# A change to a kernel

A Trainium2 kernel in raw Bass. Each change is traced through the code before it is run; then its result is given, and at the end why.

## The inputs

From the reference program:

~~~python
kernel_name = 'mk_decoder_preln_d1_seqx_r4_0e44dd'
~~~

The reference program's inputs, by name, type and shape:

~~~text
x: float32 [4, 512, 256]
ctx_768: float32 [4, 512, 192]
L0_attn_Wq: float32 [256, 256]
L0_attn_Wk: float32 [256, 256]
L0_attn_Wv: float32 [256, 256]
L0_attn_Wo: float32 [256, 256]
L0_attn_bo: float32 [256]
L0_xattn_Wq: float32 [256, 256]
L0_xattn_bq: float32 [256]
L0_xattn_Wkv: float32 [192, 512]
L0_xattn_bkv: float32 [512]
L0_xattn_Wo: float32 [256, 256]
L0_xattn_bo: float32 [256]
L0_ffn_gate_weight: float32 [8, 256]
L0_ffn_ln_gamma: float32 [256]
L0_ffn_ln_beta: float32 [256]
L0_ffn_wi: float32 [8, 256, 1024]
L0_ffn_wo: float32 [8, 1024, 256]
L0_ffn_conf_w1: float32 [128, 256]
L0_ffn_conf_b1: float32 [128]
L0_ffn_conf_w2: float32 [1, 128]
L0_ffn_conf_b2: float32 [1]
L0_ffn_comp_w: float32 [1, 256]
L0_ffn_comp_b: float32 [1]
~~~

## The kernel

This version passes the check below. Parts that the changes do not touch are left out, as marked.

~~~python
from contextlib import ExitStack
import concourse.bass as bass
from concourse import mybir
P = 128
F32 = mybir.dt.float32
F32R = mybir.dt.float32r
BF16 = mybir.dt.bfloat16
I32 = mybir.dt.int32
ALU = mybir.AluOpType
ACT = mybir.ActivationFunctionType
AX_X = mybir.AxisListType.X
B, S, D = 4, 512, 256
DC = 192
H, HD = 16, 16
E, I, CAP = 8, 1024, 512
N_TOK = B * S
T = S // P
C = D // P
CK = DC // 2
G, GH = 4, 4
IC = I // P
EPS = 1e-5
SCALE = HD ** -0.5
SLOTS = E * CAP
Q_PLACES = (0, 1, 0)
K_PLACES = (1, 2, 2)
PLACE_OF = {"q": (0, 1, 2), "k": (2, 1, 0)}
SROWS = HD * (3 + len(Q_PLACES))
NPB = 3
XROWS = SROWS + 2
C_PRE, C_MQ, C_MK, C_ID, C_REV, C_JUNK, C_COS, C_SIN = 0, 128, 256, 384, 512, 520, 524, 588
C_ALL = C_SIN + T * HD
SEGMENTS = [(a, 2 * pair + p) for pair in range(B // 2) for a in range(2) for p in range(2)]
JOBS = [(a, b, g) for a, b in SEGMENTS for g in range(G)]
SLOTS_OF_JOB = T * GH
AT_MAX, AT_MAX_MOVE = 19, 20
AT_EXP, AT_PV = 27, 31
AT_OT = AT_PV + SLOTS_OF_JOB + 2
AT_NORM = AT_OT + 1
N_SLOTS = SLOTS_OF_JOB * (len(JOBS) - 1) + AT_NORM + 1
N_S, N_E = 3, 2
PARTS_OF = {"lnx": 6, "lny": 6, "fin": 7, "xT": 2, "qk": 4, "v": 2, "rT": 5, "kc": 3, "vc": 2, "oT": 2, "o": 2, "yT": 2,
            "qc": 3, "tT": 2, "logit": 1, "rank": 1}
AHEAD = [(f, n) for f in (("lnx", 0), ("xT", 0), ("qk", 0), ("rT", 0), ("v", 0)) for n in range(PARTS_OF[f[0]])]
FILL = {}
def add_fills():
    def put(step, slot, f, every=1):
        for n in range(PARTS_OF[f[0]]):
            FILL.setdefault(min(step * SLOTS_OF_JOB + slot + n * every, N_SLOTS - 1), []).append((f, n))
# ... lines 50 to 78 left out
SPLIT_KINDS = ("rT", "kc", "qc")
NO_BANK = ("lnx", "lny", "fin")
S_USES = ([(h, tiles) for h in range(GH) for tiles in ((3,), (0, 2), (1,))],
          [(h, (q,)) for h in range(GH) for q in range(T)])
def at_slot(slot, stage):
    j, n = divmod(slot - stage, SLOTS_OF_JOB)
    return (JOBS[j], n) if 0 <= j < len(JOBS) else (None, n)
def job_at(slot, stage):
    j, n = at_slot(slot, stage)
    return j if n == 0 else None
def scores_at(slot):
    j, n = at_slot(slot, 0)
    return [(j, k) for k in range(n * len(S_USES[j[0]]) // SLOTS_OF_JOB, (n + 1) * len(S_USES[j[0]]) // SLOTS_OF_JOB)] if j else []
def values_at(slot):
    j, n = at_slot(slot, AT_PV)
    rate = SLOTS_OF_JOB / (SLOTS_OF_JOB - 2)
    return [(j, k) for k in range(int((n - 2) * rate), int((n - 1) * rate))] if j and n >= 2 else []
def walk():
    for f, n in AHEAD:
        yield ("fill", f, n)
    for slot in range(N_SLOTS):
        yield ("slot", slot)
        for f, n in FILL.get(slot, ()):
            yield ("fill", f, n)
# ... lines 103 to 129 left out
def build(nc, x, ctxT, consts, wqkv, wo, xwq, xwkv, xwo, bq, bk, rows5, gateT, wi, wo_e, out):
    cnt = Counts()
    spill = nc.dram_tensor("spill", [NPB, P, 3, S], BF16, kind="Internal")
    disp = nc.dram_tensor("disp", [SLOTS + N_TOK, D], F32, kind="Internal")
    ydram = nc.dram_tensor("ydram", [SLOTS, D], F32, kind="Internal")
    resid = nc.dram_tensor("resid", [B, S, D], F32, kind="Internal")
    with ExitStack() as stack:
        def sb(name, shape, dt=F32):
            return stack.enter_context(nc.sbuf_tensor(name, shape, dt))
        def sem(name):
            return stack.enter_context(nc.semaphore(name))
        def two(name):
            return [sem(name + "0"), sem(name + "1")]
        cst = sb("cst", [P, C_ALL - 3 * P])
        cosT = cst[:, C_COS - C_ID:C_COS - C_ID + T * HD].rearrange("p (t d) -> p t d", t=T)
        sinT = cst[:, C_SIN - C_ID:C_SIN - C_ID + T * HD].rearrange("p (t d) -> p t d", t=T)
        identf = cst[:, 0:P]
        cstb = sb("cstb", [P, 4 * P], BF16)
        prefb, maskqb, maskkb, identb = (cstb[:, n * P:(n + 1) * P] for n in range(4))
        onesb = sb("onesb", [P, P], BF16)
        wqkv_sb = sb("wqkv_sb", [P, C, 3 * D])
        wo_sb = [sb("wo_sb", [P, C, D]), sb("xwo_sb", [P, C, D])]
        xwq_sb = sb("xwq_sb", [P, C, D])
        xwkv_sb = sb("xwkv_sb", [CK, 2, 2 * D])
        bq_sb = sb("bq_sb", [P, C])
        bk_sb = sb("bk_sb", [P, C])
        rows_sb = sb("rows_sb", [P, 5, D])
        bo_sb = [rows_sb[:, 0, :], rows_sb[:, 1, :]]
        bv_sb, gam_sb, bet_sb = (rows_sb[:, n, :] for n in (2, 3, 4))
        gate_sb = sb("gate_sb", [P, C, E])
        xn = [sb("xn0", [P, T, D]), sb("xn1", [P, T, D])]
        tok = sb("tok", [P, T, D])
        xnT = sb("xnT", [P, C, S])
        ctx_sb = sb("ctx_sb", [CK, 2, S])
        rs = sb("rs", [P, 2, 2 * D])
        att = sb("att", [P, T, D])
        attT = sb("attT", [P, C, S])
        pv_sb = sb("pv_sb", [P, S])
        cst4 = pv_sb
        rem32 = sb("rem32", [P, 2, S])
        parts = sb("parts", [P, NPB, 3, S], BF16)
        rsum = sb("rsum", [P, 2, T, GH])
        mx = sb("mx", [P, 2, GH, T])
        nmx = sb("nmx", [P, 2, 2, GH * T], BF16)
        mrow = sb("mrow", [2 * GH * T, 2, P], BF16)
        stats = sb("stats", [P, T, 6])
        mv = sb("mv", [P, T, 2])
        scale2 = sb("scale2", [P, T])
        var2 = sb("var2", [P, 2, T])
        guess2 = sb("guess2", [P, 2, T])
# ... lines 180 to 193 left out
        with ExitStack() as attention:
            def sba(name, shape, dt=F32):
                return attention.enter_context(nc.sbuf_tensor(name, shape, dt))
            prob = sba("prob", [P, T, GH, S])
            qst = [sba(f"qst{p}", [P, H, S], BF16) for p in range(2)]
            kst = [sba(f"kst{p}", [P, H, S], BF16) for p in range(2)]
            V = [sba(f"v{p}", [P, T, H, 2 * HD]) for p in range(2)]
            xb = [sba(f"xb{n}", [P, T, D]) for n in range(3)]
            rot = sba("rot", [P, T, 2 * D])
        with ExitStack() as experts:
            def sbe(name, shape, dt=F32):
                return experts.enter_context(nc.sbuf_tensor(name, shape, dt))
            w_raw = sbe("w_raw", [P, 2, 2 * C * I])
            sbe("under_w_hi", [P, 2, 2 * C * I])
            h_all = sbe("h_all", [P, IC, CAP])
            sbe("under_h_hi", [P, IC, CAP])
            dsp = sbe("dsp", [P, 2, T, D])
            yb = sbe("yb", [P, 2, T, D])
        w_lo = sb("w_lo", [P, 2, 2 * C * I], F32R)
        w_hi = sb("w_hi", [P, 2, 2 * C * I], F32R)
        h_lo = sb("h_lo", [P, IC, CAP], F32R)
        h_hi = sb("h_hi", [P, IC, CAP], F32R)
        sb("under_rows", [P, 4, T, D])
        x_hi = sb("x_hi", [P, 2, C, CAP], F32R)
        x_lo = sb("x_lo", [P, 2, C, CAP], F32R)
        yg, rg = (k[:, :, :].rearrange("p h s -> p (h s)").bitcast(F32).rearrange("p (n d) -> p n d", n=B * T) for k in kst)
        def wi_of(w, par):
            return w[:, par, 0:C * I].rearrange("p (c d) -> p c d", c=C)
        def wo_of(w, par):
            return w[:, par, C * I:2 * C * I].rearrange("p (c d) -> p c d", c=IC)
        ps = stack.enter_context(nc.psum_tensor("ps", [P, 8, S], F32))
# ... lines 225 to 227 left out
        r_bank = [ps[:, n, :] for n in (6, 7)]
# ... lines 229 to 236 left out
        rot_ready = sem("rot_ready")
# ... lines 238 to 246 left out
        pv_full, pv_moved = sem("pv_full"), sem("pv_moved")
# ... lines 248 to 253 left out
        w_hi_ready, wi_lo_ready, wo_lo_ready, x_hi_ready, h_split = (sem(n) for n in ("w_hi_ready", "wi_lo_ready", "wo_lo_ready", "x_hi_ready", "h_split"))
        t_full, t_free, h_full, h_free, y_full, y_free = (sem(n) for n in ("t_full", "t_free", "h_full", "h_free", "y_full", "y_free"))
        d_wi, d_wo, d_dsp, d_y = two("d_wi"), two("d_wo"), two("d_dsp"), two("d_y")
# ... lines 257 to 259 left out
        def wait(eng, s, value):
            if value > 0:
                eng.wait_ge(s, value)
        def wait_credit(eng, s, value):
            eng.wait_ge(s, value + 1)
        def either_width(eng, e, body):
            tokens = eng.value_load(icount[0:1, bass.ds(e, 1)], min_val=0, max_val=N_TOK)
            with eng.If(tokens > CAP // 2):
                body(CAP)
            with eng.Else():
                body(CAP // 2)
        def weights_low(eng, par, n, ready):
            q = slice(n * I, (n + 1) * I)
            eng.tensor_tensor(w_lo[:, par, q], w_raw[:, par, q], w_hi[:, par, q].bitcast(F32), ALU.subtract).then_inc(ready, 1)
        def part(f, n, level):
            k_side = f[0] == "kc" or f[0] == "rT" and n % 2 == 1
            return parts[:, cnt.split[f + (n,)] % NPB, PLACE_OF["k" if k_side else "q"][level], :]
        def full(eng, name):
            n = cnt.ring[name]
            eng.wait_ge(ring_full[n % 2], n // 2 + 1)
        def bank(name):
            return r_bank[cnt.ring[name] % 2]
        def filled(ins, name):
            ins.then_inc(ring_full[cnt.ring[name] % 2], 1)
        def moved(eng, *names):
            for n in (0, 1):
                wait(eng, ring_moved[n], max([cnt.ring[name] // 2 + 1 for name in names if cnt.ring[name] % 2 == n], default=0))
        def ring_uses(n):
            return (len(cnt.ring) + 1 - n) // 2
        def moves(ins, name):
            ins.then_inc(ring_moved[cnt.ring[name] % 2], 1)
        def stack_full(a, b):
            return ((b // 2) * 2 + a + 1) * 16 * (1 + len(Q_PLACES))
        def max_rows_sent(j):
            a, b, g = j
            return ((b // 2) * 2 + a) * 32 + 32
        @block.sync
        def _(sp):
            def stack_places(f):
                p = f[1] % 2
                if f[0] == "rT":
                    return [(qst[p], d_q[p][0], 0, 0), (kst[p], d_k[p][0], 0, 0), (qst[p], d_q[p][1], 1, 0), (kst[p], d_k[p][1], 1, 0)]
                stk, sems = (kst[p], d_k[p]) if f[0] == "kc" else (qst[p], d_q[p])
                return [(stk, sems[c], c, 1) for c in range(C)]
            def load_wi(e, par):
                sp.dma_start(wi_of(w_raw, par), wi[e].rearrange("(c p) n -> p c n", p=P)).then_inc(d_wi[par], 16)
            def load_wo(e, par):
                sp.dma_start(wo_of(w_raw, par), wo_e[e].rearrange("(c p) n -> p c n", p=P)).then_inc(d_wo[par], 16)
            sent = []
            def stack_part(f, n):
                places = stack_places(f)
                if n < len(places):
                    k = cnt.split[f + (n,)]
                    sp.wait_ge(lo_ready, k + 1)
                    if k >= NPB:
                        sp.wait_ge(*sent[k - NPB])
                    sp.dma_start(spill[k % NPB], parts[:, k % NPB, :, :]).then_inc(d_spill[k % NPB], 16)
                if n > 0:
                    k = cnt.split[f + (n - 1,)]
                    stk, done, c, a = places[n - 1]
                    sp.wait_ge(d_spill[k % NPB], 16 * (k // NPB + 1))
                    sp.dma_start(stk[0:3 * HD, 8 * c:8 * c + 8, :], spill[k % NPB].rearrange("(h d) j n -> (d j) h n", h=8)).then_inc(done, 16)
                    for i, j in enumerate(Q_PLACES if stk in qst else K_PLACES):
                        sp.dma_start(stk[(3 + i) * HD:(4 + i) * HD, 8 * c:8 * c + 8, :],
                                     spill[k % NPB, :, j, :].rearrange("(h d) n -> d h n", h=8)).then_inc(done, 16)
                    sent.append((done, stack_full(a, f[1])))
            def max_job(j):
                a, b, g = j
                k = JOBS.index(j)
                moved(sp, ("max", j))
                for part in range(2):
                    sp.dma_start(qst[b % 2][SROWS + part:SROWS + part + 1, GH * g:GH * g + GH, :].rearrange("p h (t c) -> p (h t) c", c=P),
                                 mrow[16 * part:16 * part + 16, k % 2, :]).then_inc(d_max[b % 2][g], 16)
            def load_rows(b):
                sp.dma_start(xb[b % 3][:, :, :], x[b].rearrange("(t p) d -> p t d", p=P)).then_inc(d_x[b % 3], 16)
            def load_ctx(b):
                sp.dma_start(ctx_sb[:, :, :], ctxT[b].rearrange("(c p) n -> p c n", p=CK)).then_inc(d_ctx, 16)
            def fill(f, n):
                kind, b = f[0:2]
                if kind in SPLIT_KINDS:
                    stack_part(f, n)
                if f == ("oT", B - 1, 1) and n == 0:
                    sp.wait_ge(pv_full, len(JOBS))
                    for par in range(2):
                        load_wi(par, par)
                        load_wo(par, par)
                if kind == "vc" and n == 1 and b + 1 < B:
                    full(sp, ("vc", b, 1))
                    load_ctx(b + 1)
                if kind == "fin" and n == PARTS_OF["fin"] - 1:
                    sp.wait_ge(res_ready, b + 1)
                    sp.dma_start(resid[b].rearrange("(t p) d -> p t d", p=P), xn[b % 2][:, :, :]).then_inc(d_res[b % 2], 16)
                    if b + 3 < B:
                        load_rows(b + 3)
            load_rows(0)
            sp.dma_start(cst[:, :], consts[:, C_ID:C_ALL]).then_inc(d_cst, 16)
            sp.dma_start(cst4[:, :], consts[:, 0:4 * P]).then_inc(d_cst, 16)
            sp.dma_start(wqkv_sb[:, :, :], wqkv.rearrange("(c p) n -> p c n", p=P)).then_inc(d_wqkv, 16)
            load_rows(1)
            for dst, src in ((wo_sb[0], wo), (xwq_sb, xwq), (wo_sb[1], xwo), (gate_sb, gateT)):
                sp.dma_start(dst[:, :, :], src.rearrange("(c p) n -> p c n", p=P)).then_inc(d_w, 16)
            sp.dma_start(xwkv_sb[:, :, :], xwkv.rearrange("(c p) n -> p c n", p=CK)).then_inc(d_w, 16)
            sp.dma_start(bq_sb[:, :], bq).then_inc(d_w, 16)
            sp.dma_start(bk_sb[:, :], bk).then_inc(d_w, 16)
# ... lines 364 to 375 left out
            def load_slots(e, par):
                sp.dma_start(dsp[:, par, :, :], disp[bass.ds(e * CAP, CAP), :].rearrange("(t p) d -> p t d", p=P)).then_inc(d_dsp[par], 16)
            for n in (0, 1):
                sp.wait_ge(ring_full[n], ring_uses(n))
            sp.wait_ge(d_scat, B * T * 16)
            for par in range(2):
                load_slots(par, par)
            sp.wait_ge(t_full, C)
            load_slots(2, 0)
            with sp.Fori(0, E // 2) as u:
                for par in range(2):
                    sp.wait_ge(h_full, u * (2 * IC) + (par + 1) * IC)
                    load_wi((u * 2 + (par + 2)) % E, par)
                    sp.wait_ge(t_full, u * (2 * C) + (par + 2) * C)
                    load_slots((u * 2 + (par + 3)) % E, 1 - par)
                    sp.wait_ge(y_full, u * 4 + 2 * par + 2)
                    load_wo((u * 2 + (par + 2)) % E, par)
                    wait_credit(sp, y_free, u * 4 + 2 * par + 2)
                    sp.dma_start(ydram[bass.ds(u * (2 * CAP) + par * CAP, CAP), :].rearrange("(t p) d -> p t d", p=P),
                                 yb[:, par, :, :]).then_inc(d_y[par], 16)
            for par in range(2):
                wait_credit(sp, d_y[par], 8 * E)
            for b in range(B):
                sp.dma_start(rg[:, 4 * b:4 * b + 4, :], resid[b].rearrange("(t p) d -> p t d", p=P)).then_inc(d_rg, 16)
            for b in range(B):
                sp.wait_ge(o_ready, 4 * b + 4)
                sp.dma_start(out[b].rearrange("(t p) d -> p t d", p=P), rg[:, 4 * b:4 * b + 4, :]).then_inc(d_out, 16)
            sp.wait_ge(d_out, 16 * B)
            for par in range(2):
                sp.wait_ge(d_wi[par], 8 * E + 16)
                sp.wait_ge(d_wo[par], 8 * E + 16)
                sp.wait_ge(d_dsp[par], 8 * E + (32, 16)[par])
        @block.gpsimd
        def _(pool):
            pool.memset(onesb[:, :], 1.0).then_inc(c_ready, 1)
            pool.memset(count[:, :], 0.0).then_inc(c_ready, 1)
            pool.memset(tok[:, :, :], 0.0).then_inc(z_ready, 1)
            for v in V:
                pool.memset(v[:, :, :, HD:2 * HD], 1.0).then_inc(v_ready, 1)
            pool.wait_ge(v_ready, 2)
            pool.memset(kst[0][SROWS:XROWS, :, :], 1.0).then_inc(v_ready, 1)
            pool.wait_ge(v_ready, 3)
            pool.memset(kst[1][SROWS:XROWS, :, :], 1.0).then_inc(v_ready, 1)
            pool.wait_ge(v_ready, 4)
            def add_bias(a, b):
                f = ("lnx", "lny")[a], b
                pool.wait_ge(xn_ready, (cnt.norm[f] + 1) * T)
                pool.wait_ge(d_w, 16 * 8)
                for t in range(T):
                    ins = pool.tensor_tensor(xb[b % 3][:, t, :], xb[b % 3][:, t, :], bo_sb[a], ALU.add)
                ins.then_inc(bias_ready, 1)
            def fill(f, n):
                kind, b = f[0:2]
                if kind == "lnx" and n == 5:
                    add_bias(0, b)
                if kind == "lny" and n == 5:
                    add_bias(1, b)
                if kind == "qk":
                    moved(pool, f + (n,))
                    pool.tensor_tensor(rot[:, n, :], rot[:, n, :], rs[:, n % 2, :], ALU.add).then_inc(rot_ready, 1)
                if kind in SPLIT_KINDS and n > 0:
                    k = cnt.split[f + (n - 1,)]
                    pool.wait_ge(mid_ready, k + 1)
                    pool.tensor_tensor(part(f, n - 1, 2), rem32[:, k % 2, :], part(f, n - 1, 1), ALU.subtract).then_inc(lo_ready, 1)
                if f == ("fin", B - 1) and n == 0:
                    for k in (0, 1):
                        pool.wait_ge(w_hi_ready, k + 1)
                        weights_low(pool, 0, k, wi_lo_ready)
                if kind == "fin" and n == 6:
                    for t in range(T):
                        pool.wait_ge(tokg_ready, b * T + t + 1)
                        pool.tensor_tensor(tok[:, t, :], tok[:, t, :], bet_sb, ALU.add).then_inc(tok_ready, 1)
                    pool.tensor_tensor(xn[b % 2][:, :, :], xn[b % 2][:, :, :], xb[b % 3][:, :, :], ALU.add).then_inc(res_ready, 1)
                if kind == "rank":
                    pool.wait_ge(idx_ready, b + 1)
                    pool.wait_ge(d_zero, 16 * E)
                    for t in range(T):
                        pool.indirect_dma_start(disp[:, :], bass.IndirectOffsetOnAxis(ap=sidx[:, t:t + 1], axis=0),
                                                tok[:, t, :], None).then_inc(d_scat, 16)
            for w in walk():
                if w[0] == "fill":
                    fill(*w[1:])
            with pool.Fori(0, E // 2) as u:
                for par in range(2):
                    for k in (0, 1):
                        pool.wait_ge(w_hi_ready, u * 8 + par * 4 + 5 + k)
                        weights_low(pool, 1 - par, k, wi_lo_ready)
            for par in range(2):
                wait_credit(pool, d_y[par], 8 * E)
            for n in range(16):
                pool.indirect_dma_start(yg[:, n, :], None, ydram[:, :],
                                        bass.IndirectOffsetOnAxis(ap=gidx[:, n // T, n % T:n % T + 1], axis=0)).then_inc(d_yg[n], 16)
        @block.scalar
        def _(act):
            def move(name, dst, func=ACT.Copy, src=None, **kw):
                full(act, name)
                moves(act.activation(dst, bank(name) if src is None else src, func, **kw), name)
            def exp(j, m):
                kt, h = divmod(m, GH)
                q0 = kt * P if j[0] == 0 else 0
                n = cnt.exp[j, m]
                act.wait_ge(e_full, n + 1)
                act.activation(prob[:, kt, h, q0:S], e_bank[n % N_E][:, q0:S], ACT.Exp, scale=SCALE).then_inc(e_done, 1)
            def split(f, n):
                bias = {"kc": bk_sb, "qc": bq_sb}.get(f[0])
                if bias is not None:
                    act.wait_ge(d_w, 16 * 8)
                if n < PARTS_OF[f[0]] - 1:
                    k = cnt.split[f + (n,)]
                    wait(act, d_spill[k % NPB], 16 * (k // NPB))
                    full(act, f + (n,))
                    if bias is None:
# ... lines 488 to 491 left out
                if n > 0:
                    k = cnt.split[f + (n - 1,)]
                    moved(act, f + (n - 1,))
                    act.activation(part(f, n - 1, 1), rem32[:, k % 2, :], ACT.Copy).then_inc(mid_ready, 1)
            def weights_high(par, n):
                q = slice(n * I, (n + 1) * I)
                act.activation(w_hi[:, par, q], w_raw[:, par, q], ACT.Copy).then_inc(w_hi_ready, 1)
            def fill(f, n):
                kind, b = f[0:2]
                if f == ("fin", B - 1) and n == 0:
                    act.wait_ge(d_wi[0], 16)
                    act.wait_ge(d_wo[0], 16)
                    for k in range(4):
                        weights_high(0, k)
                if kind in ("xT", "yT", "tT"):
                    move(f + (n,), xnT[:, n, :])
                if kind == "oT":
                    move(f + (n,), attT[:, n, :])
                if kind == "v":
                    name = f + (n,)
                    move(name, V[b % 2][:, 2 * n:2 * n + 2, :, 0:HD], src=bank(name).rearrange("p (t h d) -> p t h d", t=2, h=H))
                if kind in SPLIT_KINDS:
                    split(f, n)
                if kind == "logit":
                    moved(act, f + (0,))
                    act.activation(ez[:, :, :], z[:, :, :], ACT.Exp).then_inc(ez_ready, 1)
            for w in walk():
                if w[0] == "fill":
                    fill(*w[1:])
                else:
                    slot = w[1]
                    if job_at(slot, AT_PV + SLOTS_OF_JOB):
                        j = job_at(slot, AT_PV + SLOTS_OF_JOB)
                        act.wait_ge(pv_full, JOBS.index(j) + 1)
                        if JOBS.index(j) > 0:
                            full(act, ("ot", JOBS[JOBS.index(j) - 1]))
                        act.activation(pv_sb[:, :], pv_bank, ACT.Copy).then_inc(pv_moved, 1)
                    j, n = at_slot(slot, AT_EXP)
                    if j:
                        exp(j, n)
            def slots_high(par):
                for c in range(C):
                    act.activation(x_hi[:, par, c, :], ps[:, c, :], ACT.Copy).then_inc(x_hi_ready, 1)
            act.wait_ge(t_full, C)
            slots_high(0)
            act.wait_ge(count_ready, 1)
            with act.Fori(0, E // 2) as u:
                for par in range(2):
                    def hidden(width):
                        for n in range(IC):
                            act.wait_ge(h_full, u * (2 * IC) + par * IC + n + 1)
                            act.activation(h_all[:, n, 0:width], ps[:, 2 + n % 4, 0:width], ACT.Gelu).then_inc(h_free, 1)
                            if n in (IC // 2 - 1, IC - 1):
                                act.wait_ge(d_wi[1 - par], (u + par) * 16 + 16)
                                weights_high(1 - par, n // (IC // 2))
                    either_width(act, u * 2 + par, hidden)
                    act.wait_ge(t_full, u * (2 * C) + (par + 2) * C)
                    slots_high(1 - par)
                    act.wait_ge(d_wo[1 - par], (u + par) * 16 + 16)
                    for k in (2, 3):
                        weights_high(1 - par, k)
        @block.tensor
        def _(pe):
            def take(name, *reads):
                for n in (0, 1):
                    counts = [cnt.ring[r] // 2 + 1 for r in reads if cnt.ring[r] % 2 == n]
                    counts += [cnt.ring[name] // 2] * (cnt.ring[name] % 2 == n)
                    wait(pe, ring_moved[n], max(counts, default=0))
                return bank(name)
            def turn(name, src, ready=None, value=None, reads=()):
                dst = take(name, *reads)
                for t in range(T):
                    if ready is not None:
                        pe.wait_ge(ready, value + t + 1)
                    mm = pe.transpose(dst[:, t * P:(t + 1) * P], src(t), identf)
                filled(mm, name)
            def product(dst, n_chunks, lhsT, rhs):
                for c in range(n_chunks):
                    mm = pe.matmul(dst, lhsT(c), rhs(c), start=(c == 0), stop=(c == n_chunks - 1))
                return mm
            def score(j, n):
# ... lines 573 to 579 left out
                for qt in tiles:
# ... lines 581 to 585 left out
                    o += w
                mm.then_inc(s_full, 1)
            def score_T(j, m):
                a, b, g = j
# ... lines 590 to 599 left out
                if a == 0:
                    mm = pe.matmul(dst[:, q0:q0 + P], identb, maskkb, start=False, stop=True, skip_group_check=True)
                mm.then_inc(e_full, 1)
            def values(j, m):
                a, b, g = j
                kt, hh = divmod(m, GH)
                if m == 0:
                    wait(pe, pv_moved, JOBS.index(j))
                    if g == 0:
                        moved(pe, *(((("v", b, n) if a == 0 else ("vc", b, n)) for n in range(2))))
# ... lines 610 to 613 left out
                if m == SLOTS_OF_JOB - 1:
                    mm.then_inc(pv_full, 1)
            def turn_max(j):
                name = ("max", j)
                k = JOBS.index(j)
                dst = take(name).bitcast(BF16)
                pe.wait_ge(mx_ready, k + 1)
                filled(pe.transpose(dst[0:2 * GH * T, 0:P], nmx[:, k % 2, :, :].rearrange("p j n -> p (j n)"), identb), name)
            def slot_work(slot):
# ... lines 623 to 635 left out
                if job_at(slot, AT_OT):
                    j = job_at(slot, AT_OT)
                    pe.wait_ge(pv_moved, JOBS.index(j) + 1)
                    turn(("ot", j), lambda t: pv_sb[:, t * P:(t + 1) * P])
            def fill(f, n):
                kind, b = f[0:2]
                p = b % 2
                if kind in ("xT", "yT"):
                    turn(f + (n,), lambda t: xn[p][:, t, n * P:(n + 1) * P], xn_ready, T * cnt.norm["lnx" if kind == "xT" else "lny", b])
                if kind == "tT":
                    turn(f + (n,), lambda t: tok[:, t, n * P:(n + 1) * P], tok_ready, b * T)
                if kind == "oT":
                    turn(f + (n,), lambda t: att[:, t, n * P:(n + 1) * P], reads=(("ot", (f[2], b, G - 1)),))
                if kind == "qk":
                    pe.wait_ge(d_wqkv, 16)
                    dst = take(f + (n,), ("xT", b, 0), ("xT", b, 1))
                    filled(product(dst, C, lambda c: xnT[:, c, n * P:(n + 1) * P], lambda c: wqkv_sb[:, c, 0:2 * D]), f + (n,))
                if kind == "rT" and n < 4:
                    j = (0, 2, 1, 3)[n]
                    turn(f + (n,), lambda t: rot[:, t, j * P:(j + 1) * P], rot_ready, b * T)
                if kind == "kc" and n < C:
                    pe.wait_ge(d_ctx, 16 * b + 16)
                    pe.wait_ge(d_w, 16 * 8)
                    dst = take(f + (n,))
                    filled(product(dst, 2, lambda c: xwkv_sb[:, c, n * P:(n + 1) * P], lambda c: ctx_sb[:, c, :]), f + (n,))
                if kind == "qc" and n < C:
                    dst = take(f + (n,), ("yT", b, 0), ("yT", b, 1))
                    filled(product(dst, C, lambda c: xwq_sb[:, c, n * P:(n + 1) * P], lambda c: xnT[:, c, :]), f + (n,))
                if kind in ("v", "vc", "o"):
                    chunks, lhs, rhs, reads = {
                        "v": (C, xnT, wqkv_sb[:, :, 2 * D:3 * D], ()),
                        "vc": (2, ctx_sb, xwkv_sb[:, :, D:2 * D], ()),
                        "o": (C, attT, wo_sb[f[-1] % 2], (("oT",) + f[1:] + (0,), ("oT",) + f[1:] + (1,))),
                    }[kind]
                    dst = take(f + (n,), *reads)
                    for i in range(2):
                        t = 2 * n + i
                        mm = product(dst[:, i * D:(i + 1) * D], chunks, lambda c: lhs[:, c, t * P:(t + 1) * P], lambda c: rhs[:, c, :])
                    filled(mm, f + (n,))
                if kind == "logit":
                    dst = take(f + (0,), ("tT", b, 0), ("tT", b, 1))
                    for t in range(T):
                        mm = product(dst[:, t * E:(t + 1) * E], C, lambda c: xnT[:, c, t * P:(t + 1) * P], lambda c: gate_sb[:, c, :])
                    filled(mm, f + (0,))
                if kind == "rank":
                    dst = take(f + (0,))
                    pe.wait_ge(oh_ready, b + 1)
                    oh = onehotb[:, :, :].rearrange("p t e -> p (t e)")
                    pe.matmul(dst[:, 0:T * E], prefb, oh, start=True, stop=True, skip_group_check=True)
                    for k in range(1, T):
                        pe.matmul(dst[:, k * E:T * E], onesb[:, :], oh[:, 0:(T - k) * E], start=False, stop=True, skip_group_check=True)
                    for t in range(T):
                        mm = pe.matmul(dst[:, T * E:(T + 1) * E], onesb[:, :], oh[:, t * E:(t + 1) * E], start=False,
                                       stop=True, skip_group_check=True)
                    filled(mm, f + (0,))
# ... lines 691 to 694 left out
            for w in walk():
                if w[0] == "fill":
                    fill(*w[1:])
                else:
                    slot_work(w[1])
            def turn_slots(par, loads, used):
                pe.wait_ge(d_dsp[par], loads)
                for c in range(C):
                    if used is not None:
                        pe.wait_ge(t_free, used + c)
                    for t in range(T):
                        mm = pe.transpose(ps[:, c, :][:, t * P:(t + 1) * P], dsp[:, par, t, c * P:(c + 1) * P], identf)
                    mm.then_inc(t_full, 1)
            pe.wait_ge(s_free, len(cnt.score))
            turn_slots(0, 16, None)
            pe.wait_ge(e_done, len(cnt.exp))
            for n in (0, 1):
                pe.wait_ge(ring_moved[n], ring_uses(n))
            def product3(dst, chunks, lhsT_hi, lhsT_lo, rhs_hi, rhs_lo):
                k = 0
                for c in range(chunks):
                    for lhsT, rhs in ((lhsT_hi, rhs_hi), (lhsT_hi, rhs_lo), (lhsT_lo, rhs_hi)):
                        k += 1
                        mm = pe.matmul(dst, lhsT(c), rhs(c), start=(k == 1), stop=(k == 3 * chunks))
                return mm
            pe.wait_ge(count_ready, 1)
            with pe.Fori(0, E // 2) as u:
                for par in range(2):
                    def expert(width):
                        for n in range(IC):
                            k = par * IC + n
                            wait_credit(pe, h_free, u * (2 * IC) + max(k - 3, 0))
                            product3(ps[:, 2 + n % 4, 0:width], C,
                                     lambda c: wi_of(w_hi, par)[:, c, n * P:(n + 1) * P], lambda c: wi_of(w_lo, par)[:, c, n * P:(n + 1) * P],
                                     lambda c: x_hi[:, par, c, 0:width], lambda c: x_lo[:, par, c, 0:width]).then_inc(h_full, 1)
                        turn_slots(1 - par, (u + par) * 16 + 16, u * 4 + 2 * par + 1)
                        pe.wait_ge(wo_lo_ready, u * 4 + par * 2 + 2)
                        pe.wait_ge(h_split, u * (2 * IC) + (par + 1) * IC)
                        for half in range(2):
                            k = 2 * par + half
                            wait_credit(pe, y_free, u * 4 + max(k - 1, 0))
                            if half * (CAP // 2) >= width:
                                continue
                            for i in range(2):
                                t = 2 * half + i
                                mm = product3(r_bank[half][:, i * D:(i + 1) * D], IC,
                                              lambda n: h_hi[:, n, t * P:(t + 1) * P], lambda n: h_lo[:, n, t * P:(t + 1) * P],
                                              lambda n: wo_of(w_hi, par)[:, n, :], lambda n: wo_of(w_lo, par)[:, n, :])
                            mm.then_inc(y_full, CAP // width)
                    pe.wait_ge(t_free, u * 4 + 2 * par + 2)
                    pe.wait_ge(wi_lo_ready, u * 4 + par * 2 + 2)
                    either_width(pe, u * 2 + par, expert)
        @block.vector
        def _(dve):
            links = [0]
            def link(ins):
                links[0] += 1
                ins.then_inc(chain, 1)
                dve.wait_ge(chain, links[0])
            def rsqrt_start(twice):
                k = slice(0, 2 if twice else 1)
                v, guess, dst = var2[:, k, :], guess2[:, k, :], rstd2[:, k, :]
                link(dve.tensor_scalar(var2[:, 0, :], mv[:, :, 1], EPS, None, ALU.add))
                if twice:
                    link(dve.scalar_tensor_tensor(out=var2[:, 1, :], in0=var2[:, 0, :], scalar=EPS, in1=mv[:, :, 1],
                                                  op0=ALU.mult, op1=ALU.add))
                link(dve.tensor_scalar(guess.bitcast(I32), v.bitcast(I32), 1, None, ALU.logical_shift_right))
                link(dve.tensor_scalar(dst.bitcast(I32), guess.bitcast(I32), -1.0, float(0x5f3759df), ALU.mult, ALU.add))
                newton_step(twice)
            def newton_step(twice):
                k = slice(0, 2 if twice else 1)
                v, guess, dst = var2[:, k, :], guess2[:, k, :], rstd2[:, k, :]
                link(dve.tensor_tensor(guess, dst, dst, ALU.mult))
                link(dve.scalar_tensor_tensor(out=guess, in0=guess, scalar=-0.5, in1=v, op0=ALU.mult, op1=ALU.mult))
                link(dve.scalar_tensor_tensor(out=dst, in0=guess, scalar=1.5, in1=dst, op0=ALU.add, op1=ALU.mult))
# ... lines 770 to 787 left out
            def rope(f, t):
                name = f + (t,)
                full(dve, name)
                if t >= 2:
                    dve.wait_ge(rot_ready, f[1] * T + t - 1)
                src = bank(name).rearrange("p (h d) -> p h d", d=HD)
                pr = src.rearrange("p h (i two) -> p h i two", two=2)
# ... lines 795 to 803 left out
            def split(f, n):
                k = cnt.split[f + (n,)]
                bias = {"kc": bk_sb, "qc": bq_sb}.get(f[0])
                dve.wait_ge(hi_ready, k + 1)
                wait(dve, lo_ready, k - 1)
                if bias is None:
                    ins = dve.tensor_tensor(rem32[:, k % 2, :], bank(f + (n,)), part(f, n, 0), ALU.subtract)
                else:
                    ins = dve.scalar_tensor_tensor(out=rem32[:, k % 2, :], in0=bank(f + (n,)), scalar=bias[:, n:n + 1],
                                                   in1=part(f, n, 0), op0=ALU.add, op1=ALU.subtract)
                moves(ins, f + (n,))
# ... lines 815 to 825 left out
            def negate(j):
                par = JOBS.index(j) % 2
                dve.wait_ge(s_free, cnt.score[j, len(S_USES[j[0]]) - 1] + 1)
                m = mx[:, par, :, :].rearrange("p h t -> p (h t)")
                link(dve.tensor_scalar(nmx[:, par, 0, :], m, -1.0, None, ALU.mult))
                dve.scalar_tensor_tensor(out=nmx[:, par, 1, :], in0=m, scalar=-1.0, in1=nmx[:, par, 0, :],
                                         op0=ALU.mult, op1=ALU.subtract).then_inc(mx_ready, 1)
            def max_rows(j):
                k = JOBS.index(j)
                full(dve, ("max", j))
                if k >= 2:
                    a, b, g = JOBS[k - 2]
                    dve.wait_ge(d_max[b % 2][g], max_rows_sent(JOBS[k - 2]))
                moves(dve.tensor_copy(mrow[:, k % 2, :], bank(("max", j)).bitcast(BF16)[0:2 * GH * T, 0:P]), ("max", j))
            def normalise(j):
                a, b, g = j
                k = JOBS.index(j) % 2
                full(dve, ("ot", j))
                src = bank(("ot", j)).rearrange("p (t h d) -> p t h d", t=T, h=GH)
                link(dve.reciprocal(rsum[:, k, :, :], src[:, :, :, HD:HD + 1].rearrange("p t h o -> p t (h o)")))
                for t in range(T):
                    i = dve.tensor_tensor(att[:, t, g * GH * HD:(g + 1) * GH * HD].rearrange("p (h d) -> p h d", h=GH), src[:, t, :, 0:HD],
                                          rsum[:, k, t, :].rearrange("p (h o) -> p h o", o=1).to_broadcast([P, GH, HD]), ALU.mult)
                moves(i, ("ot", j))
# ... lines 850 to 862 left out
            def col(k):
                return small[:, k, :]
            def wide(k):
                return small[:, k, :].rearrange("p (t o) -> p t o", o=1).to_broadcast([P, T, E])
            rev = cst[:, C_REV - C_ID:C_REV - C_ID + E].rearrange("p (o e) -> p o e", o=1).to_broadcast([P, T, E])
            TOP, LAST, DEN, PROB, RANK, KEEP, BASE, KRANK, DIFF, PICK = range(10)
# ... lines 869 to 890 left out
            def fill(f, n):
                kind, b = f[0:2]
                if kind == "lnx" and n == 0:
                    dve.wait_ge(d_x[b % 3], 16 * (b // 3) + 16)
                if kind == "lny" and n == 4:
                    wait(dve, d_res[b % 2], 16 * (b // 2))
                if kind in ("lnx", "lny"):
                    norm_part(f, n)
                if kind == "qk":
                    rope(f, n)
                if kind == "kc":
                    dve.wait_ge(d_w, 16 * 8)
                if kind in SPLIT_KINDS and n < PARTS_OF[kind] - 1:
                    split(f, n)
                if kind == "vc":
                    full(dve, f + (n,))
                    src = bank(f + (n,)).rearrange("p (t h d) -> p t h d", t=2, h=H)
                    for i in range(2):
                        ins = dve.tensor_tensor(V[b % 2][:, 2 * n + i, :, 0:HD], src[:, i, :, :],
                                                bv_sb.rearrange("p (h d) -> p h d", h=H), ALU.add)
                    moves(ins, f + (n,))
                if kind == "o":
                    dve.wait_ge(bias_ready, cnt.bias[("lnx", "lny")[f[2]], b] + 1)
                    full(dve, f + (n,))
                    rows = xb[b % 3][:, 2 * n:2 * n + 2, :]
                    moves(dve.tensor_tensor(rows, bank(f + (n,)).rearrange("p (t d) -> p t d", t=2), rows, ALU.add), f + (n,))
                    moved(dve, f + (n,))
                if kind == "fin" and n < 6:
                    norm_part(f, n)
                    if n == 3:
                        link(dve.tensor_tensor(scale2[:, :], var2[:, 0, :], rstd2[:, 0, :], ALU.mult))
                        link(dve.tensor_tensor(scale2[:, :], scale2[:, :], rstd2[:, 1, :], ALU.mult))
                if kind == "fin" and n == 6:
                    dve.wait_ge(d_w, 16 * 8)
                    if b == 0:
                        dve.wait_ge(d_zero, 16 * E)
                    dve.wait_ge(xn_ready, (cnt.norm[f] + 1) * T)
                    wait(dve, d_scat, b * (16 * T))
                    for t in range(T):
                        dve.scalar_tensor_tensor(out=tok[:, t, :], in0=xn[b % 2][:, t, :], scalar=scale2[:, t:t + 1], in1=gam_sb,
                                                 op0=ALU.mult, op1=ALU.mult).then_inc(tokg_ready, 1)
                if kind == "logit":
                    route_logits(f)
                if kind == "rank":
                    route_ranks(f)
# ... lines 936 to 954 left out
            def slots_low(par, c):
                dve.tensor_tensor(x_lo[:, par, c, :], ps[:, c, :], x_hi[:, par, c, :].bitcast(F32), ALU.subtract).then_inc(t_free, 1)
            for k in (2, 3):
                dve.wait_ge(w_hi_ready, k + 1)
                weights_low(dve, 0, k, wo_lo_ready)
            dve.wait_ge(count_ready, 1)
            for c in range(C):
                dve.wait_ge(x_hi_ready, c + 1)
                slots_low(0, c)
            with dve.Fori(0, E // 2) as u:
                for par in range(2):
                    def hidden_parts(width):
                        for n in range(IC):
                            w = slice(0, width)
                            wait_credit(dve, h_free, u * (2 * IC) + par * IC + n + 1)
                            dve.tensor_copy(h_hi[:, n, w], h_all[:, n, w]).then_inc(h_hi_ready, 1)
                            dve.wait_ge(h_hi_ready, u * (2 * IC) + par * IC + n + 1)
                            dve.tensor_tensor(h_lo[:, n, w], h_all[:, n, w], h_hi[:, n, w].bitcast(F32), ALU.subtract).then_inc(h_split, 1)
                    either_width(dve, u * 2 + par, hidden_parts)
                    for c in range(C):
                        dve.wait_ge(x_hi_ready, u * (2 * C) + (par + 1) * C + c + 1)
                        slots_low(1 - par, c)
                    for k in (2, 3):
                        dve.wait_ge(w_hi_ready, u * 8 + par * 4 + 5 + k)
                        weights_low(dve, 1 - par, k, wo_lo_ready)
                    wait_credit(dve, d_y[par], u * 16)
                    for half in range(2):
                        k = 2 * par + half
                        dve.wait_ge(y_full, u * 4 + k + 1)
                        dve.tensor_copy(yb[:, par, 2 * half:2 * half + 2, :],
                                        r_bank[half].rearrange("p (t d) -> p t d", t=2)).then_inc(y_free, 1)
            dve.wait_ge(d_rg, 16 * B)
            for n in range(16):
                dve.wait_ge(d_yg[n], 16)
# ... lines 989 to 991 left out
def kernel(**inputs):
# ... lines 993 to 997 left out
    def get(name):
        return np.asarray(inputs[name])
# ... lines 1000 to 1031 left out
    args = [nc.dram_tensor("in_" + k, a.shape, mb.dt.from_np(a.dtype), kind="ExternalInput").ap() for k, a in arrays.items()]
    args.append(nc.dram_tensor("out_0", (B, S, D), F32, kind="ExternalOutput").ap())
# ... lines 1034 to 1037 left out
~~~

## The check

Each version is built for the chip and then run in the instruction-level simulator with its race detector on. The run must end, and the outputs must be finite and agree with the reference within bounds. A version can fail by a data race, a semaphore race, a deadlock, NaN or inf, wrong values, a read of memory that it has not written, or a refusal by the build. The simulator fills memory that was never written with NaN and refuses most reads of bytes that still belong to an earlier tile.

## Change 1, to the kernel above

~~~diff
--- before.py
+++ after.py
@@ -19,6 +19,7 @@
 CK = DC // 2
 G, GH = 4, 4
 IC = I // P
+DOWN_LAG = 3
 EPS = 1e-5
 SCALE = HD ** -0.5
 SLOTS = E * CAP
@@ -384,12 +385,12 @@
             load_slots(2, 0)
             with sp.Fori(0, E // 2) as u:
                 for par in range(2):
-                    sp.wait_ge(h_full, u * (2 * IC) + (par + 1) * IC)
+                    sp.wait_ge(wi_lo_ready, u * 4 + par * 2 + 2)
                     load_wi((u * 2 + (par + 2)) % E, par)
+                    sp.wait_ge(wo_lo_ready, u * 4 + par * 2 + 2)
+                    load_wo((u * 2 + (par + 2)) % E, par)
                     sp.wait_ge(t_full, u * (2 * C) + (par + 2) * C)
                     load_slots((u * 2 + (par + 3)) % E, 1 - par)
-                    sp.wait_ge(y_full, u * 4 + 2 * par + 2)
-                    load_wo((u * 2 + (par + 2)) % E, par)
                     wait_credit(sp, y_free, u * 4 + 2 * par + 2)
                     sp.dma_start(ydram[bass.ds(u * (2 * CAP) + par * CAP, CAP), :].rearrange("(t p) d -> p t d", p=P),
                                  yb[:, par, :, :]).then_inc(d_y[par], 16)
@@ -541,15 +542,16 @@
                         for n in range(IC):
                             act.wait_ge(h_full, u * (2 * IC) + par * IC + n + 1)
                             act.activation(h_all[:, n, 0:width], ps[:, 2 + n % 4, 0:width], ACT.Gelu).then_inc(h_free, 1)
-                            if n in (IC // 2 - 1, IC - 1):
+                            if n in (1, 2):
                                 act.wait_ge(d_wi[1 - par], (u + par) * 16 + 16)
-                                weights_high(1 - par, n // (IC // 2))
+                                weights_high(1 - par, n - 1)
+                            if n in (3, 4):
+                                act.wait_ge(d_wo[1 - par], (u + par) * 16 + 16)
+                                weights_high(1 - par, n - 1)
+                            if n == 5:
+                                act.wait_ge(t_full, u * (2 * C) + (par + 2) * C)
+                                slots_high(1 - par)
                     either_width(act, u * 2 + par, hidden)
-                    act.wait_ge(t_full, u * (2 * C) + (par + 2) * C)
-                    slots_high(1 - par)
-                    act.wait_ge(d_wo[1 - par], (u + par) * 16 + 16)
-                    for k in (2, 3):
-                        weights_high(1 - par, k)
         @block.tensor
         def _(pe):
             def take(name, *reads):
@@ -720,27 +722,34 @@
             pe.wait_ge(count_ready, 1)
             with pe.Fori(0, E // 2) as u:
                 for par in range(2):
+                    def up(n, width):
+                        k = par * IC + n
+                        wait_credit(pe, h_free, u * (2 * IC) + max(k - 3, 0))
+                        product3(ps[:, 2 + n % 4, 0:width], C,
+                                 lambda c: wi_of(w_hi, par)[:, c, n * P:(n + 1) * P], lambda c: wi_of(w_lo, par)[:, c, n * P:(n + 1) * P],
+                                 lambda c: x_hi[:, par, c, 0:width], lambda c: x_lo[:, par, c, 0:width]).then_inc(h_full, 1)
+                    def down(n, width):
+                        if n == 0:
+                            pe.wait_ge(wo_lo_ready, u * 4 + par * 2 + 2)
+                            wait_credit(pe, y_free, u * 4 + 2 * par)
+                        pe.wait_ge(h_split, u * (2 * IC) + par * IC + n + 1)
+                        for t in range(width // P):
+                            half, i = divmod(t, 2)
+                            q = slice(t * P, (t + 1) * P)
+                            for k, (lhs, rhs) in enumerate(((h_hi, w_hi), (h_hi, w_lo), (h_lo, w_hi))):
+                                mm = pe.matmul(r_bank[half][:, i * D:(i + 1) * D], lhs[:, n, q], wo_of(rhs, par)[:, n, :],
+                                               start=(n == 0 and i == 0 and k == 0), stop=(n == IC - 1 and k == 2), skip_group_check=True)
+                            if n == IC - 1 and i == 1:
+                                mm.then_inc(y_full, CAP // width)
                     def expert(width):
                         for n in range(IC):
-                            k = par * IC + n
-                            wait_credit(pe, h_free, u * (2 * IC) + max(k - 3, 0))
-                            product3(ps[:, 2 + n % 4, 0:width], C,
-                                     lambda c: wi_of(w_hi, par)[:, c, n * P:(n + 1) * P], lambda c: wi_of(w_lo, par)[:, c, n * P:(n + 1) * P],
-                                     lambda c: x_hi[:, par, c, 0:width], lambda c: x_lo[:, par, c, 0:width]).then_inc(h_full, 1)
-                        turn_slots(1 - par, (u + par) * 16 + 16, u * 4 + 2 * par + 1)
-                        pe.wait_ge(wo_lo_ready, u * 4 + par * 2 + 2)
-                        pe.wait_ge(h_split, u * (2 * IC) + (par + 1) * IC)
-                        for half in range(2):
-                            k = 2 * par + half
-                            wait_credit(pe, y_free, u * 4 + max(k - 1, 0))
-                            if half * (CAP // 2) >= width:
-                                continue
-                            for i in range(2):
-                                t = 2 * half + i
-                                mm = product3(r_bank[half][:, i * D:(i + 1) * D], IC,
-                                              lambda n: h_hi[:, n, t * P:(t + 1) * P], lambda n: h_lo[:, n, t * P:(t + 1) * P],
-                                              lambda n: wo_of(w_hi, par)[:, n, :], lambda n: wo_of(w_lo, par)[:, n, :])
-                            mm.then_inc(y_full, CAP // width)
+                            up(n, width)
+                            if n == 1:
+                                turn_slots(1 - par, (u + par) * 16 + 16, u * 4 + 2 * par + 1)
+                            if n >= DOWN_LAG:
+                                down(n - DOWN_LAG, width)
+                        for n in range(IC - DOWN_LAG, IC):
+                            down(n, width)
                     pe.wait_ge(t_free, u * 4 + 2 * par + 2)
                     pe.wait_ge(wi_lo_ready, u * 4 + par * 2 + 2)
                     either_width(pe, u * 2 + par, expert)
@@ -964,19 +973,19 @@
             with dve.Fori(0, E // 2) as u:
                 for par in range(2):
                     def hidden_parts(width):
+                        w = slice(0, width)
                         for n in range(IC):
-                            w = slice(0, width)
                             wait_credit(dve, h_free, u * (2 * IC) + par * IC + n + 1)
                             dve.tensor_copy(h_hi[:, n, w], h_all[:, n, w]).then_inc(h_hi_ready, 1)
                             dve.wait_ge(h_hi_ready, u * (2 * IC) + par * IC + n + 1)
                             dve.tensor_tensor(h_lo[:, n, w], h_all[:, n, w], h_hi[:, n, w].bitcast(F32), ALU.subtract).then_inc(h_split, 1)
+                            if n in (4, 5):
+                                dve.wait_ge(w_hi_ready, u * 8 + par * 4 + 3 + n)
+                                weights_low(dve, 1 - par, n - 2, wo_lo_ready)
                     either_width(dve, u * 2 + par, hidden_parts)
                     for c in range(C):
                         dve.wait_ge(x_hi_ready, u * (2 * C) + (par + 1) * C + c + 1)
                         slots_low(1 - par, c)
-                    for k in (2, 3):
-                        dve.wait_ge(w_hi_ready, u * 8 + par * 4 + 5 + k)
-                        weights_low(dve, 1 - par, k, wo_lo_ready)
                     wait_credit(dve, d_y[par], u * 16)
                     for half in range(2):
                         k = 2 * par + half
~~~

### Trace

1. The diff in order, without judgement.
 - `DOWN_LAG = 3`: a constant.
 - SP loop: the `h_full` wait before `load_wi` becomes `wi_lo_ready`. The `y_full` wait before `load_wo` becomes `wo_lo_ready`, and `load_wo` moves ahead of `load_slots`. Touches `w_raw`, `d_wi`, `d_wo`.
 - ACT: `weights_high` moves to n = 1..4 and `slots_high` to n = 5, inside the branch. Touches `w_hi`, `x_hi`, banks 0 and 1.
 - PE: `up` and `down` are interleaved with a lag of 3, `turn_slots` follows n = 1, and the r banks (6, 7) accumulate over n.
 - DVE: `weights_low` for k = 2, 3 moves to n = 4, 5 of `hidden_parts`.

2. SP counts. Write e = 2u + par. Pool does two `weights_low` on `wi_lo_ready` before the loop and two per expert, so expert e's wi low parts are complete at 2(e+1) = `u * 4 + par * 2 + 2`. DVE gives the same count on `wo_lo_ready`. First trip: 2 and 2, both available from the prologue. Middle, e = 3: 8. Last, e = 7: 16, produced during e = 6. The counts are reachable. The new waits establish that `w_raw[par]` has been read by ACT, and by Pool or DVE. Whether that alone frees the bytes depends on where `w_raw` lies.

3. Placement of `w_raw`. `experts` is an ExitStack opened after `attention` has closed, and it closes before `w_lo = sb("w_lo", ...)`. Bytes per partition, in order inside it: `w_raw` 2 × 4096 × 4 = 32768; `under_w_hi` 32768; `h_all` 8 × 512 × 4 = 16384; `under_h_hi` 16384; `dsp` 8192; `yb` 8192. After the scope closes, from the same base: `w_lo` 32768, `w_hi` 32768, `h_lo` 16384, `h_hi` 16384, `under_rows` 4 × 4 × 256 × 4 = 16384. The two lists match exactly: `w_lo` lies on `w_raw`, `w_hi` on `under_w_hi`, `h_lo` on `h_all`, `h_hi` on `under_h_hi`, and `under_rows` covers `dsp` and `yb`. The placeholder names confirm the overlay. Hence `eng.tensor_tensor(w_lo[:, par, q], w_raw[:, par, q], w_hi...` works in place: after it, the bytes of `w_raw[par]` are the low weights that PE reads.

4. Does the new SP wait then protect `w_lo[par]`? The removed `sp.wait_ge(h_full, u * (2 * IC) + (par + 1) * IC)` held the load until all eight up products of expert e had read wi's low part. The removed `sp.wait_ge(y_full, u * 4 + 2 * par + 2)` held the wo load until the down products had finished. The new waits are met when `w_lo[par]` has just been written, before its readers.
 Trip u = 0, par = 0: `wi_lo_ready >= 2` holds after Pool's prologue. SP issues `load_wi(2, 0)` into `w_raw[:, 0, 0:2048]`, which is `w_lo[:, 0, 0:2048]`. PE meanwhile needs `wi_of(w_lo, par)[:, c, n * P:(n + 1) * P]` with par = 0 for n = 0..7, and itself waits only on `wi_lo_ready >= 2`, `t_free >= 2` and `h_free`. Nothing PE increments in expert 0 precedes the load: SP's earlier `t_full >= C` comes from the prologue's turn. So DMA write and PE reads are unordered.
 The wo half is alike: `wo_lo_ready >= 2` lets `load_wo(2, 0)` overwrite `w_lo[:, 0, 2048:4096]`, which `down` reads as `wo_of(w_lo, 0)` for n = 0..7.
 Middle trip e = 3: `wi_lo_ready >= 8` can be met while expert 2 runs, before PE's up products of expert 3. The same holds at e = 7, where the wrapped load of expert 1 strikes `w_lo[1]`.
 No later wait in SP precedes these DMAs; no completion of the same expert's PE reads feeds this load. This is a fault.

5. Remaining: ACT. Does `weights_high(1 - par, ...)` at n = 1 overwrite `w_hi[1-par]` still read by down of e−1? ACT has waited for `h_full` of up(1) of e, and PE issues that after every down of e−1. The tensor-engine page of the Trainium skill gives matmuls program-order completion, so the write is ordered. Counts on `d_wi[1 - par]`: e = 0 waits 16, e = 7 waits 80, against 1 + 4 loads of 16 on that parity. Both are met.

6. PSUM. `down` sets start only at n = 0, i = 0, k = 0 of each half. The PSUM page says this clears the bits of the whole bank over the quadrants written, so columns 256..511 (i = 1), with start False, overwrite first and then add. The up products use banks 2..5 and the turns 0 and 1, so no other group clears banks 6 or 7 in between. The `y_free` wait `u * 4 + 2 * par` plus credit covers both halves of e−1. `y_full` rises by 1 + 1 at width 512 and by 2 at width 256. This closes.

7. `h_all` on `h_lo`: could gelu n of e overwrite `h_lo[:, n]` still read by down of e−1? Gelu n waits for up(n) of e, which follows all downs of e−1 on PE. DVE then writes `h_hi` after `h_free`, hence after the same point. Within an expert, each n is a separate column block, and DVE's low part comes after its high copy by `h_hi_ready`. This closes.

8. Deadlock. ACT at n = 1 of e needs the load SP issued in iteration e−1, which needs `y_free` of e−2 and `wi_lo` of e−1. DVE at n = 4, 5 needs `w_hi_ready` 4e+7 and 4e+8, produced by ACT at n = 3, 4. PE's down(0) of e needs `wo_lo` from DVE in e−1. ACT at n = 5 needs the turn after up(1). Every edge points backwards, so no cycle.

9. Weighing. Counts, accumulation and progress hold; the early weight loads do not. The waits they replaced protected `w_lo`, which shares bytes with `w_raw`. The first conflict is `load_wi(2, 0)` against PE's up products of expert 0, unordered on every schedule; the wo half follows. Wrong low weights would be the consequence, but the race detector meets the unordered pair first. The forecast is a data race.

Verdict before the run: it fails with a data race (chance of passing: 4 in 100).

### Result

The version read memory that it had not written, or went out of bounds.

~~~text
RuntimeError: Attempt to read data for sbuf tensor w_lo (id: 69) accessed memory that's potentially conflicting with
  - w_raw (line 206, 
~~~

## Trying a fix

Step 4 found this fault. The refused read of `w_lo` conflicting with `w_raw`, whose file line is given as 206, is its overlap; the message is cut there. Both load waits must count PE's finished readers: `h_full` for wi, `y_full` for wo.

~~~diff
--- before.py
+++ after.py
@@ -386,7 +386,7 @@
             with sp.Fori(0, E // 2) as u:
                 for par in range(2):
-                    sp.wait_ge(wi_lo_ready, u * 4 + par * 2 + 2)
+                    sp.wait_ge(h_full, u * (2 * IC) + (par + 1) * IC)
                     load_wi((u * 2 + (par + 2)) % E, par)
-                    sp.wait_ge(wo_lo_ready, u * 4 + par * 2 + 2)
+                    sp.wait_ge(y_full, u * 4 + 2 * par + 2)
                     load_wo((u * 2 + (par + 2)) % E, par)
                     sp.wait_ge(t_full, u * (2 * C) + (par + 2) * C)
~~~

All eight up products of e now precede `load_wi`, and the last down product precedes `load_wo`, at either width. ACT in e needs loads that SP issues after the products of e-1, which PE issues before up(0) of e, so no cycle appears. `load_slots` now follows `y_full`, but its rows are first turned in expert e+2. The interleaved PE and ACT work stays. The remaining risk is a second fault in that work, hidden so far. Chance of passing: 89 in 100.

The patched version passed the check.

The pass confirms that restoring both waits on PE's readers removes the refusal and that no second fault shows in this check; the patched version was not run on a chip. It is a cure. "Must" holds only while `w_lo` lies on `w_raw`. The patch gives up the early weight loads, and `load_slots`, still behind `load_wo`, now also waits for `y_full`. The interleaved products and moved splits stay. No other printed place needs mending.

## Why change 1 failed

The deciding rule is in the check's text and the message: most reads of bytes under one name while they belong to another tensor are refused. In the passing kernel, the `h_full` wait on all `IC` up products of the expert and the `y_full` wait on its down products held the two loads back.

By the code a chip would be harmed too: raw weights could replace residuals before PE reads them (not run).

The trace in hindsight. Steps 3 and 4 reached the cause, and the patched version bears them out. Step 9 went wrong with "the race detector meets the unordered pair first". That order was assumed. The check also "refuses most reads of bytes that still belong to an earlier tile", and step 3 had just shown the bytes carrying two names.

The prologue points to the refusal. SP needs only `t_full` at `C` and two counts that the prologue supplies, while PE also waits for `t_free` at 2, after ACT's and DVE's slot work. The load is therefore likely to be issued before the read.

Step 4's middle trip is true of the count: `wi_lo_ready` may reach 8 during expert 2. It leaves out that SP is still held by `wait_credit(sp, y_free, u * 4 + 2 * par + 2)` of trip e = 2. The load for e = 3 goes out only after that wait, and it is still unordered against expert 3's own reads.

Step 4 is also wrong that PE "itself waits only on" `wi_lo_ready`, `t_free` and `h_free` for n = 0..7. The turn after n = 1 waits for `d_dsp`, and `down`, which runs from n = 3 on, waits for `wo_lo_ready`, `y_free` and `h_split`. None of these orders the load after PE's reads, so the conclusion stands.

The trace named no second fault, and the run of the patched version showed none.

To carry over. When a wait before a reload is replaced by one on the readers of the raw buffer, check whether an in-place result shares its bytes under another name and who reads that last. Where two tensors share bytes, consider the ownership refusal as well as the race detector when forecasting which fires first.
